# A change to a kernel

A Trainium2 kernel in raw Bass. Each change is traced through the code before it is run; then its result is given, and at the end why.

## The inputs

From the reference program:

~~~python
kernel_name = 'mk_pixart_resid_d2_seqx_r2_9dcc82'
~~~

The reference program's inputs, by name, type and shape:

~~~text
x: float32 [4, 2048, 512]
ctx_1024: float32 [4, 154, 512]
condB_tau: float32 [4]
fside_BxS2_0: float32 [4, 154]
L0_xcond_Wq: float32 [512, 512]
L0_xcond_bq: float32 [512]
L0_xcond_Wk: float32 [512, 512]
L0_xcond_bk: float32 [512]
L0_xcond_Wv: float32 [512, 512]
L0_xcond_bv: float32 [512]
L0_xcond_Wo: float32 [512, 512]
L0_xcond_bo: float32 [512]
L0_ffn_gate_weight: float32 [32, 512]
L0_ffn_gate_up_proj: float32 [32, 768, 512]
L0_ffn_down_proj: float32 [32, 512, 384]
L1_xcond_Wq: float32 [512, 512]
L1_xcond_bq: float32 [512]
L1_xcond_Wk: float32 [512, 512]
L1_xcond_bk: float32 [512]
L1_xcond_Wv: float32 [512, 512]
L1_xcond_bv: float32 [512]
L1_xcond_Wo: float32 [512, 512]
L1_xcond_bo: float32 [512]
L1_ffn_routing_token: float32 [512]
L1_ffn_light_gamma: float32 [512]
L1_ffn_light_w1: float32 [512, 256]
L1_ffn_light_b1: float32 [256]
L1_ffn_light_w2: float32 [256, 512]
L1_ffn_light_b2: float32 [512]
L1_ffn_heavy_gamma: float32 [512]
L1_ffn_heavy_w1: float32 [512, 2048]
L1_ffn_heavy_b1: float32 [2048]
L1_ffn_heavy_w2: float32 [2048, 512]
L1_ffn_heavy_b2: float32 [512]
~~~

## The kernel

This version passes the check below. Parts that the changes do not touch are left out, as marked.

~~~python
from contextlib import ExitStack
import math
import concourse.bass as bass
from concourse import mybir
F32 = mybir.dt.float32
F32R = mybir.dt.float32r
BF16 = mybir.dt.bfloat16
I32 = mybir.dt.int32
ALU = mybir.AluOpType
ACT = mybir.ActivationFunctionType
AX = mybir.AxisListType.X
P = 128
B, SEQ, D = 4, 2048, 512
NTOK = B * SEQ
KEYS = 154
KTAIL = KEYS - P
HEADS, DK = 16, 32
HG = P // DK
GROUPS = HEADS // HG
TROWS = HG * KTAIL
DC = D // P
TG = 4
GTOK = TG * P
NG = NTOK // GTOK
NT = NTOK // P
E, F, CAP, TOPK = 32, 384, 512, 8
FC = F // P
CC = CAP // P
# ... lines 29 to 31 left out
LIGHT, HEAVY = 256, 2048
HC = HEAVY // P
XW = D + E
XS = D + 4
EPS = 1e-5
UNITS = TG * GROUPS
KROWS = 3 * DK + 2
OPERAND_ALIGN = 2048
class Sems:
    def __init__(self, nc, ctx, tag, names):
        self.by = {n: nc.alloc_semaphore(f"{tag}_{n}") for n in names.split()}
# ... lines 43 to 53 left out
def product(pe, out, left, right, start, stop):
    pe.matmul(out, left[0], right[0], start=start, stop=False)
    pe.matmul(out, left[0], right[1], start=False, stop=False)
    return pe.matmul(out, left[1], right[0], start=False, stop=stop)
def rows(dram, group, width=None):
    v = dram[bass.ds(group * GTOK, GTOK), 0:width] if width else dram[bass.ds(group * GTOK, GTOK), :]
    return v.rearrange("(s p) d -> p s d", p=P)
def constants(nc, ctx, c):
    c["ident"] = ctx.enter_context(nc.sbuf_tensor("ident", [P, P], F32))
    c["ps"] = ctx.enter_context(nc.psum_tensor("ps", [P, 8, 512], F32))
    with ExitStack() as own:
        s = Sems(nc, own, "cst", "zero")
        block = own.enter_context(nc.Block())
        @block.gpsimd
        def _(pool):
            pool.memset(c["ident"][:], 0.0).then_inc(s["zero"], 1)
            pool.wait_ge(s["zero"], 1)
            pool.affine_select(out=c["ident"][:], in_=c["ident"][:], compare_op=ALU.not_equal, fill=1.0,
                               base=0, pattern=[[-1, P]], channel_multiplier=1)
def reached(engine, sem, value):
# ... lines 74 to 80 stand in the diff
    k = {}
    k["ctxT"] = context_view(c) if c else sb("ctxT", [P, DC, B, KEYS])
    k["tailT"] = sb("tailT", [P, DC, B * KTAIL])
    k["wk"], k["wv"] = c["x_turn"] if c else sb("wk", [P, DC, D]), sb("wv", [P, DC, D])
    k["bk"], k["bv"] = sb("bk", [P, DC]), sb("bv", [P, D])
    k["tau"] = sb("tau", [P, B])
    k["kf"] = sb("kf", [P, 4, 2, KEYS])
    k["high"], k["low"] = (sb(f"k_{part}", [P, B, GROUPS, KEYS], F32R) for part in ("high", "low"))
# ... lines 89 to 105 left out
        for at, rows_of in ((0, k["high"]), (DK, k["high"]), (2 * DK, k["low"])):
# ... lines 107 to 110 left out
def store_tails(sp, scr, l, k, s):
    for h in range(HG):
        sp.dma_start(scr[f"vt{l}"].rearrange("b (n h) (g e d) -> h (b n) g e d", h=HG, e=HG, d=DK)[h, :, :, h, :],
                     k["vt"][:].rearrange("n (g e d) -> n g e d", e=HG, d=DK)[:, :, h, :]).then_inc(s["stored"], 16)
KV_STORED = 16 * (2 * 3 * HG + 2 + HG)
KV_JOBS = 13
def kv_products(pe, ps, k, s, banks, freed, wk_in, ctx_in, between=None):
    pe.wait_ge(wk_in, 16)
    pe.wait_ge(ctx_in, 16)
    for j in range(KV_JOBS):
# ... lines 121 to 127 left out
        if j == KV_JOBS - 1:
            pe.wait_ge(s["tail"], 1)
# ... lines 130 to 141 left out
def key_value_phase(nc, a, scr, c):
    with ExitStack() as ctx:
        def sb(name, shape, dt=F32):
            return ctx.enter_context(nc.sbuf_tensor(f"kv_{name}", shape, dt))
# ... lines 146 to 149 left out
        ps = c["ps"]
# ... lines 151 to 185 left out
        def _(act):
            act.wait_ge(s["ctx_in"], 16)
            act.copy(k["tailT"][:].rearrange("p k (b n) -> p k b n", b=B), k["ctxT"][:, :, :, P:KEYS]).then_inc(s["tail"], 1)
        @block.vector
        def _(dve):
            dve.memset(zero[:], 0.0).then_inc(s["zeroed"], 1)
            dve.wait_ge(s["tau_in"], 32)
            dve.tensor_scalar(k["tau"][:], k["tau"][:], 1.0 / math.sqrt(DK), None, ALU.mult).then_inc(s["scaled"], 1)
            dve.wait_ge(s["scaled"], 1)
            for j in range(KV_JOBS):
                bank = j % 8
                if j == 8:
                    dve.wait_ge(s["delta_in"], 16)
                    dve.tensor_scalar(delta[:], delta[:], 1.0 / math.sqrt(DK), None, ALU.mult).then_inc(s["dscaled"], 1)
# ... lines 200 to 202 left out
                    dve.tensor_tensor(dlow[:], delta[:], dhigh[:].bitcast(F32), ALU.subtract).then_inc(s["dlow"], 1)
                    dve.wait_ge(s["wv_in"], 32)
                dve.wait_ge(s["matmul"], j + 1)
                if j < 8:
                    n, half = j % 4, j // 4
                    two = slice(2 * half, 2 * half + 2)
                    for b in (2 * half, 2 * half + 1):
                        dve.tensor_scalar(k["kf"][:, j % 2, b % 2, :], ps[:, bank, (b % 2) * KEYS:(b % 2 + 1) * KEYS],
                                          k["bk"][:, n:n + 1], k["tau"][:, b:b + 1], ALU.add, ALU.mult).then_inc(s["kf"], 1)
# ... lines 212 to 221 left out
def token_phase(nc, l, a, scr, c, x_in, x_rows):
    gate = l == 0
    with ExitStack() as ctx:
        def sb(name, shape, dt=F32):
            return ctx.enter_context(nc.sbuf_tensor(f"t{l}_{name}", shape, dt))
        def operands(name, shape):
            return [ctx.enter_context(nc.sbuf_tensor(f"t{l}_{name}_{part}", shape, F32R, align_bytes=OPERAND_ALIGN))
# ... lines 229 to 231 left out
        kst = sb("kst", [KROWS, GROUPS, HG * KEYS], F32R)
        vm, vt = sb("vm", [P, D]), sb("vt", [TROWS, D])
        x, xbo = c["x_turn"] if gate else sb("x", [P, TG, D]), sb("xbo", [P, TG, D])
        xnT, oT = operands("xnT", [P, DC, D]), operands("oT", [P, 6, D])
        qhigh, qlow = (sb(f"q_{part}", [P, 2, D], F32R) for part in ("high", "low"))
# ... lines 237 to 243 stand in the diff
        ve, rstd = sb("ve", [P, 2, TG]), sb("rstd", [P, 2, TG])
        half, eps, tick = (sb(n, [P, TG]) for n in ("half", "eps", "tick"))
        z = sb("z", [P, TG, D if gate else XS])
        if gate:
            zT = sb("zT", [P, TG, D])
            wg = sb("wg", [P, DC, E])
            part = sb("part", [P, GTOK])
            logit, top = sb("logit", [P, TG, E]), sb("top", [P, TG, TOPK])
            others, share = sb("others", [P, TG, E]), sb("share", [P, TG, E])
            weight, wsum = sb("weight", [P, 2, TG, E]), sb("wsum", [P, TG])
            sel = sb("sel", [P, 1 + TG, E], BF16)
        else:
            rt = sb("rt", [P, D])
            junk, junk2 = sb("junk", [P, D]), sb("junk2", [P, D])
            ssq, rn, score = sb("ssq", [P, TG]), sb("rn", [P, TG]), sb("score", [P, TG])
        ps = c["ps"]
        s = Sems(nc, ctx, f"t{l}",
                 "w_in wo_in wq_high wq_low wo_high wo_low k_in0 k_in1 k_in2 k_in3 v_in0 v_in1 v_in2 v_in3 x_first0 x_first1 x_first2 x_first3 x_in xbo_in ready ones x_stored z_stored "
# ... lines 262 to 268 stand in the diff
        T_BANK, A_BANK, B_BANK = 3, 6, 7
        FILL, AHEAD = (38, 2) if gate else (68, DC)
        FIRST = (T_BANK, 0, 1, 2)
        APART, BASE, SHARED = 170, (2, 854), (3, 0)
        flat = ps[:].rearrange("p b n -> p (b n)")
        STACK = 16 * 3 * HG
        PER = NG // B
# ... lines 276 to 282 left out
        OL = (23, 30, 4, 9) if gate else (17, 27, 5, 9)
        RES = (12, 16, 20, 27)
# ... lines 285 to 291 stand in the diff
        SS = (14, 17, 24, 29) if gate else (13, 21, 28, 31)
        NZ = (0, 0, 1, 1) if gate else (3, 7, 10, 13)
# ... lines 294 to 347 left out
        def _(sp):
            if not gate:
                for t in range(TG):
                    sp.dma_start(x[:, t, :], rows(x_in, 0)[:, t, :]).then_inc(s[f"x_first{t}"], 16)
# ... lines 352 to 373 left out
            def store_z(j):
                if gate:
                    sp.wait_ge(s["z"], TG * (j + 1))
                    sp.dma_start(rows(scr["xw"], j, D), z[:]).then_inc(s["z_stored"], 16)
                elif j < NG - 1:
                    sp.wait_ge(s["z"], TG * (j + 1))
                    sp.wait_ge(s["score"], j + 1)
                    sp.dma_start(rows(scr["xs"], j), z[:]).then_inc(s["z_stored"], 16)
                else:
# ... lines 383 to 386 left out
                    sp.dma_start(c["z_first"][:], rows(scr["xs"], 0)).then_inc(c["light_in"], 16)
                    sp.wait_ge(s["z"], TG * (j + 1))
                    sp.wait_ge(s["score"], j + 1)
                    sp.dma_start(rows(scr["xs"], j), c["z_last"][:]).then_inc(c["z_last_stored"], 16)
            def store_weights(j):
                sp.wait_ge(s["weighted"], j + 1)
                sp.dma_start(rows(scr["xw"], j)[:, :, D:XW], weight[:, j % 2]).then_inc(s["w_stored"], 16)
            def load_x(j):
                reached(sp, s["xnT_mm"], DC * j)
                sp.dma_start(x[:], rows(x_in, j)).then_inc(s["x_in"], 16)
            def store_x(j):
                sp.wait_ge(s["resid"], TG * (j + 1))
                sp.dma_start(rows(x_rows, j), xs[:]).then_inc(s["x_stored"], 16)
            def load_xbo(j):
                reached(sp, s["resid"], TG * j)
                sp.dma_start(xbo[:], rows(x_in, j)).then_inc(s["xbo_in"], 16)
            def first_layer(i, par, prev2, prev, cur, nxt, nxt2, before, batch):
                if i == NG:
                    sp.wait_ge(s["xnT_mm"], DC * NG)
                    sp.dma_start(x[:], a["WkT1"].rearrange("(k p) n -> p k n", p=P)).then_inc(c["key_weights_in"], 16)
                    sp.wait_ge(s["p_mm"], UNITS * NG)
# ... lines 408 to 415 stand in the diff
                    load_keys(sp, i + 1, 0)
# ... lines 417 to 429 left out
                if nxt and cur and (i + 1) % PER == 0:
                    load_values(sp, i + 1, 0)
                    load_keys(sp, i + 1, 1)
                    load_values(sp, i + 1, 1)
# ... lines 434 to 439 stand in the diff
                if cur:
# ... lines 441 to 470 left out
            sp.wait_ge(s["z_stored"], 16 * NG if gate else 16 * (NG - 1))
            sp.wait_ge(s["x_stored"], 16 * NG)
            if gate:
                store_weights(NG - 1)
                sp.wait_ge(s["w_stored"], 16 * NG)
        @block.gpsimd
        def _(pool):
# ... lines 478 to 489 left out
            def weight_low(w, raw, k, name):
                pool.tensor_tensor(w[1][:, k, :], raw[:, k, 0:D], w[0][:, k, :].bitcast(F32),
                                   ALU.subtract).then_inc(s[name], 1)
            def query_low(j, n):
                pool.wait_ge(s["q_high"], DC * j + n + 1)
                pool.tensor_tensor(qlow[:, n % 2, :], qT[:, n % 2, :], qhigh[:, n % 2, :].bitcast(F32),
# ... lines 496 to 503 stand in the diff
                    for k in range(DC):
# ... lines 505 to 507 left out
                        weight_low(wq, xs, k, "wq_low")
# ... lines 509 to 543 left out
        def _(dve):
# ... lines 545 to 553 left out
            def normed(which, kind, n, src, dst, done, tiles):
                dve.wait_ge(s[kind + "_rstd"], n + 1)
                for t in tiles:
                    dve.tensor_scalar(dst[:, t, 0:D], src[:, t, :], mv[:, which, t, 0:1],
# ... lines 558 to 564 stand in the diff
                dve.tensor_reduce(negmax[:, u, :],
                                  flat[:, at:at + HG * APART].rearrange("p (h n) -> p h n", h=HG)[:, :, 0:KEYS],
# ... lines 567 to 574 left out
            def inverse(i, v):
                dve.wait_ge(s["exped"], UNITS * i + v + 1)
                dve.reciprocal(inv[:, v, :], total[:, v, :]).then_inc(s["inv"], 1)
            def p_out(i, v):
                g, t = v // TG, v % TG
                dve.wait_ge(s["p_mm"], UNITS * i + v + 1)
                if t == 0:
                    reached(dve, s["pv"], GROUPS * i + g - 1)
                dve.tensor_copy(pTm[:, g % 2, :, t * P:(t + 1) * P],
                                ps[:, 4, :].rearrange("p (h n) -> p h n", h=HG)).then_inc(s["pTm"], 1)
            def residual(j, t):
# ... lines 586 to 589 left out
                dve.tensor_tensor(xs[:, t, :], ps[:, o_bank(j, t), :], xbo[:, t, :], ALU.add).then_inc(s["resid"], 1)
            def x_low(j, k):
                dve.wait_ge(s["xnT_high"], DC * j + k + 1)
                dve.tensor_tensor(xnT[1][:, k, :], ps[:, x_bank(j, k), :], xnT[0][:, k, :].bitcast(F32),
                                  ALU.subtract).then_inc(s["xnT_low"], 1)
            def o_low(i, par, g):
                dve.wait_ge(s["oT_high"], GROUPS * i + g + 1)
                k = o_slot(par, g)
                dve.tensor_tensor(oT[1][:, k, :], ps[:, B_BANK, :], oT[0][:, k, :].bitcast(F32),
                                  ALU.subtract).then_inc(s["oT_out"], 1)
            def z_turned(j, k):
                dve.wait_ge(s["z_mm"], DC * j + k + 1)
                if k == 0:
                    reached(dve, s["part_mm"], j)
# ... lines 604 to 610 stand in the diff
                dve.memset(tick[:], 0.0)
# ... lines 612 to 634 stand in the diff
                dve.reciprocal(wsum[:], wsum[:]).then_inc(s["inverted"], 1)
                dve.wait_ge(s["inverted"], j + 1)
                reached(dve, s["w_stored"], 16 * (j - 1))
                dve.tensor_tensor(weight[:, j % 2], share[:], wsum[:].unsqueeze(2).to_broadcast([P, TG, E]),
                                  ALU.mult).then_inc(s["weighted"], 1)
            def dot(j, t):
                reached(dve, s["dot"], TG * j + t)
                dve.tensor_tensor_reduce(out=junk[:], in0=z_of(j)[:, t, 0:D], in1=rt[:], scale=1.0,
                                         scalar=0.0, op0=ALU.mult, op1=ALU.add,
                                         accum_out=score[:, t:t + 1]).then_inc(s["dot"], 1)
            def turn(i, par, prev2, prev, cur, nxt, nxt2, before, batch):
# ... lines 646 to 648 left out
                for at in range(2 * UNITS):
# ... lines 650 to 674 left out
                            query_high(0, 1)
                    if at in QH[1:] and cur and (i, at) != (0, QH[1]):
# ... lines 677 to 684 stand in the diff
                        for t in range(TG):
                            if at == SX[t]:
# ... lines 687 to 689 left out
                        for t in range(TG):
                            if at == NX[t]:
                                normed(0, "x", i + 1, x, x, "xn", (t,))
# ... lines 693 to 705 left out
                    if prev2 and not gate:
# ... lines 707 to 710 left out
                        if at == SSQ:
                            dve.wait_ge(s["ssq"], TG * (i - 1))
                            dve.tensor_scalar(ssq[:], ssq[:], 1e-24, 1.0 / D, ALU.max, ALU.mult).then_inc(s["ssq_c"], 1)
                        if at == SCO:
                            dve.wait_ge(s["dot"], TG * (i - 1))
                            dve.tensor_copy(z_of(j)[:, :, D], score[:]).then_inc(s["score"], 1)
# ... lines 717 to 723 stand in the diff
                act.wait_ge(s["q_mm"], DC * j + n + 1)
                reached(act, s["q_low"], DC * j + n - 1)
# ... lines 726 to 731 left out
            def p_tail_out(i, g):
                act.wait_ge(s["p_mm"], UNITS * i + TG * (g + 1))
                reached(act, s["pv"], GROUPS * i + g)
                act.copy(pTt[:], ps[0:TROWS, 5, :]).then_inc(s["pTt"], 1)
            def p_out(i, v):
                g, t = v // TG, v % TG
                act.wait_ge(s["p_mm"], UNITS * i + v + 1)
                if t == 0:
                    reached(act, s["pv"], GROUPS * i + g - 1)
                act.copy(pTm[:, g % 2, :, t * P:(t + 1) * P],
                         ps[:, 4, :].rearrange("p (h n) -> p h n", h=HG)).then_inc(s["pTm"], 1)
# ... lines 743 to 755 left out
            def share_out(j):
                act.wait_ge(s["shifted"], j + 1)
                act.activation(share[:], share[:], ACT.Exp).then_inc(s["shared_out"], 1)
# ... lines 759 to 772 left out
            def turn(i, par, prev2, prev, cur, nxt, nxt2, before, batch):
# ... lines 774 to 780 left out
                for at in range(2 * UNITS):
# ... lines 782 to 784 left out
                    if at % 2 and cur:
                        act.wait_ge(s["negmax"], UNITS * i + u + 1)
                        reached(act, s["p_mm"], UNITS * i + u - 3)
# ... lines 788 to 794 stand in the diff
                        op.then_inc(s["exped"], 1)
                    for v, later in zip(PA, PL):
# ... lines 797 to 806 left out
                    if at == QO[0] and nxt:
# ... lines 808 to 810 left out
                        if not cur:
                            act.wait_ge(s["q_high"], 1)
                            for h in range(HG):
# ... lines 814 to 819 left out
                    if at in ZA and gate and prev2:
# ... lines 821 to 827 stand in the diff
                    if not gate and prev2:
# ... lines 829 to 837 left out
        def _(pe):
            ident = c["ident"]
# ... lines 840 to 843 left out
            def scores(i, u, batch):
# ... lines 845 to 848 left out
                reached(pe, s["exped"], UNITS * i + u - 1)
                for n in range(HG):
                    h = (n + 1 + SHARED[u % 2]) % HG
                    at = BASE[u % 2] + h * APART
                    if n == HG - 1:
                        reached(pe, s["shared"], UNITS * i + u)
                    mm = pe.matmul(flat[:, at:at + KEYS], stack[:, HG * (g % 2) + h, t * P:(t + 1) * P],
                                   kst[:, g, h * KEYS:(h + 1) * KEYS], start=True, stop=True)
# ... lines 857 to 869 stand in the diff
                reached(pe, s["oT_out"], GROUPS * i + g)
                pe.wait_ge(s["pTm"], UNITS * i + TG * (g + 1))
# ... lines 872 to 874 left out
                for h in range(HG):
# ... lines 876 to 893 left out
            def project(j, par, t, chunks, cur, nxt):
                if 0 in chunks:
                    if t and last(j):
                        pe.wait_ge(s["exped"], UNITS * NG)
# ... lines 898 to 914 left out
            def x_turn(j, k, prev2):
# ... lines 916 to 995 left out
def expert_slots_phase(nc, a, scr, c):
    BIG = 65536.0
    HB = 4
    with ExitStack() as ctx:
        def sb(name, shape, dt=F32):
            return ctx.enter_context(nc.sbuf_tensor(f"r_{name}", shape, dt))
# ... lines 1002 to 1010 left out
        ps = c["ps"]
# ... lines 1012 to 1096 left out
        def _(dve):
# ... lines 1098 to 1120 left out
            dve.tensor_tensor(parts[:, 1, :], base[:], parts[:, 0, :], ALU.subtract).then_inc(s["parted"], 1)
            dve.wait_ge(s["falls_mm"], 1)
            dve.tensor_copy(table[:, :, P + 2:LOOK].rearrange("t e w -> t w e"),
                            ps[0:NT + 1, HB + 1, 0:2 * E].rearrange("t (w e) -> t w e", e=E)).then_inc(s["tabled"], 1)
# ... lines 1125 to 1152 left out
def expert_phase(nc, a, scr, c):
    with ExitStack() as ctx:
        def sb(name, shape, dt=F32):
            return ctx.enter_context(nc.sbuf_tensor(f"e_{name}", shape, dt))
        def operands(name, shape, q=""):
            return [ctx.enter_context(nc.sbuf_tensor(f"e_{name}_{part}{q}", shape, F32R, align_bytes=OPERAND_ALIGN))
# ... lines 1159 to 1165 left out
        idx = [sb(f"idx{q}", [P, CC], I32) for q in range(2)]
        put_idx = sb("put_idx", [P, CC], I32)
# ... lines 1168 to 1174 stand in the diff
        one, tick = sb("one", [P, 1]), sb("tick", [P, 2, CC + 3])
        ps = c["ps"]
        s = Sems(nc, ctx, "e", "ready wgu_in wd_in idx put_idx gathered0 gathered1 scattered x_mm x_high xT weight gu_mm silu "
                               "hot look_mm rel off rel2 off2 le rank row ranked h h_high hT d_mm y wgu_high wgu_low wd_high wd_low")
        block = ctx.enter_context(nc.Block())
        def turns(engine, body):
            body(0, True, False, (True, True))
            with engine.Fori(1, E // 2 - 2) as j:
# ... lines 1183 to 1192 left out
        def _(sp):
# ... lines 1194 to 1201 left out
            def turn(j, first, last, ahead):
# ... lines 1203 to 1205 left out
                else:
                    sp.wait_ge(s["x_mm"], DC * (E - 1))
                    sp.wait_ge(s["weight"], E - 1)
# ... lines 1209 to 1212 left out
        def _(pool):
# ... lines 1214 to 1217 left out
            def gather(e, q, first):
                if not first:
                    pool.wait_ge(s["x_mm"], DC * (e - 1))
                    pool.wait_ge(s["weight"], e - 1)
# ... lines 1222 to 1379 left out
        def _(pe):
# ... lines 1381 to 1405 left out
            def expert(e, q, first, last, ahead):
                pe.wait_ge(s["wgu_low"], DC * e + DC)
                pe.wait_ge(s["xT"], DC * e + DC)
                for f in range(FC):
# ... lines 1410 to 1414 left out
                    for part in range(2):
                        for k in range(DC):
                            col = part * F + f * P
# ... lines 1418 to 1448 left out
def mixed_phase(nc, a, scr, c, out):
    LC = LIGHT // P
    R = P // B
    C = SEQ // R
    LOGK = math.log(EFF_K)
    SIZES, CLIP = (7,) * 7, 20.0
    ROUNDS = len(SIZES)
# ... lines 1456 to 1460 left out
    with ExitStack() as ctx:
        def sb(name, shape, dt=F32):
            return ctx.enter_context(nc.sbuf_tensor(f"l_{name}", shape, dt))
        def operands(name, shape):
            return [ctx.enter_context(nc.sbuf_tensor(f"l_{name}_{part}", shape, F32R, align_bytes=OPERAND_ALIGN))
# ... lines 1466 to 1469 left out
        z, xs = [c["z_first"], sb("z1", [P, TG, XS])], [sb("xs0", [P, TG, D]), c["x_sum"]]
        zT = operands("zT", [P, DC, GTOK])
        h = sb("h", [P, LC, GTOK])
        hT = operands("hT", [P, LC, GTOK])
        flat = sb("flat", [NT, P])
        sco, sbv, ex, kept = (sb(n, [P, C]) for n in ("sco", "sbv", "ex", "kept"))
        top, smax, na, shift, above, part, cap, lse = (sb(n, [P, 1]) for n in ("top", "smax", "na", "shift", "above",
                                                                               "part", "cap", "lse"))
        ones, wide, wideT, share = sb("ones", [P, R]), sb("wide", [P, 1, R]), sb("wideT", [P, 1, R]), sb("share", [P, C])
        u, below, equal, run, sel, pos, plain = (sb(n, [P, C]) for n in ("u", "below", "equal", "run", "sel", "pos",
# ... lines 1480 to 1485 left out
        same, before = sb("same", [P, P]), sb("before", [P, R])
        prior = sb("prior", [P, R])
        pick = sb("pick", [P, B, P])
        batch = sb("batch", [P, B])
        row, col = sb("row", [P, 1]), sb("col", [P, C])
# ... lines 1491 to 1495 left out
        ps = c["ps"]
# ... lines 1497 to 1503 left out
        FOUND_AT = 14
# ... lines 1505 to 1586 left out
        def _(dve):
# ... lines 1588 to 1597 left out
            def shifted(i):
# ... lines 1599 to 1603 left out
                dve.tensor_scalar(sbv[:], sco[:], shift[:], CLIP, ALU.subtract, ALU.min).then_inc(s["shifted"], 1)
                yield
                dve.tensor_scalar(above[:], na[:], shift[:], CLIP, ALU.subtract, ALU.min).then_inc(s["shifted"], 1)
# ... lines 1607 to 1746 left out
            def advance(count):
                for _ in range(count):
                    next(chain)
            dve.wait_ge(s["flat_mm"], 1)
            dve.tensor_copy(flat[:], ps[0:NT, SIDE, 0:P]).then_inc(s["flat"], 1)
# ... lines 1752 to 1765 left out
            for k in range(DC):
                dve.tensor_scalar(w1_in[:, k, :], w1_in[:, k, :], gam[:, k:k + 1], None,
                                  ALU.mult).then_inc(s["w1g"], 1)
# ... lines 1769 to 1771 left out
            dve.tensor_tensor(w1[1][:], w1_in[:], w1[0][:].bitcast(F32), ALU.subtract).then_inc(s["w_low"], 1)
            def z_low(n, k):
                if n == NG:
                    return
                dve.wait_ge(s["z_high"], DC * n + k + 1)
                dve.tensor_tensor(zT[1][:, k, :], ps[:, (DC * n + k) % 3, :], zT[0][:, k, :].bitcast(F32),
                                  ALU.subtract).then_inc(s["z_low"], 1)
            def split_h(n, f):
                dve.wait_ge(s["h_high"], LC * n + f + 1)
                dve.tensor_tensor(hT[1][:, f, :], h[:, f, :], hT[0][:, f, :].bitcast(F32),
                                  ALU.subtract).then_inc(s["hT"], 1)
# ... lines 1783 to 1789 stand in the diff
            advance(2 + 3)
            dve.wait_ge(s["w_in"], W_IN)
            high_of(dve, w2[0][:], w2_in[:]).then_inc(s["w_high"], 1)
            dve.wait_ge(s["w_high"], 2)
# ... lines 1794 to 1825 stand in the diff
                result(n, 3)
# ... lines 1827 to 1829 left out
        def _(act):
# ... lines 1831 to 1835 left out
            def exponentials(i):
                act.wait_ge(s["shifted"], 2 * i + 2)
                act.activation(ex[:], sbv[:], ACT.Exp).then_inc(s["exped"], 1)
                act.activation(cap[:], above[:], ACT.Exp).then_inc(s["exped"], 1)
# ... lines 1840 to 1847 left out
            for n in range(NG):
                for f in range(LC):
                    act.wait_ge(s["h_mm"], LC * n + f + 1)
                    reached(act, s["hT"], LC * n)
                    act.activation(h[:, f, :], ps[:, 4 + f, :], ACT.Gelu, bias=b1[:, f:f + 1]).then_inc(s["h"], 1)
                    act.wait_ge(s["h"], LC * n + f + 1)
                    reached(act, s["y_mm"], TG * n)
                    act.copy(hT[0][:, f, :], h[:, f, :]).then_inc(s["h_high"], 1)
# ... lines 1856 to 1863 left out
        def _(pe):
            pe.transpose(ps[0:NT, SIDE, 0:P], c["scores"][:], c["ident"][:]).then_inc(s["flat_mm"], 1)
            def z_turn(n, k):
# ... lines 1867 to 1873 left out
                reached(pe, s["z_low"], DC * n + k - 2)
                for t in range(TG):
                    mm = pe.transpose(ps[:, (DC * n + k) % 3, t * P:(t + 1) * P], z[n % 2][:, t, k * P:(k + 1) * P], c["ident"][:])
                mm.then_inc(s["z_mm"], 1)
# ... lines 1878 to 1893 stand in the diff
            def found_rows():
# ... lines 1895 to 1906 left out
            for n in range(NG):
# ... lines 1908 to 1911 left out
                if n == FOUND_AT:
                    found_rows()
# ... lines 1914 to 1928 stand in the diff
                    pe.wait_ge(s["na"], ROUNDS)
                    for b in range(B):
                        mm = pe.matmul(ps[:, SIDE, b:b + 1], pick[:, b, :], na[:], start=True, stop=True)
                    mm.then_inc(s["na_mm"], 1)
def heavy_phase(nc, a, scr, c, out):
    RING = 3
    with ExitStack() as ctx:
        def sb(name, shape, dt=F32):
            return ctx.enter_context(nc.sbuf_tensor(f"h_{name}", shape, dt))
# ... lines 1938 to 1943 left out
        hT = [sb(f"hT_{part}", [P, 2, CAP], F32R) for part in ("high", "low")]
        y = [sb(f"y{q}", [P, CC, D]) for q in range(2)]
        val, ex, rest, one = (sb(n, [P, 2, CC]) for n in ("val", "ex", "rest", "one"))
        ps = c["ps"]
# ... lines 1948 to 1956 left out
        def _(pool):
# ... lines 1958 to 1966 left out
            def low(m):
                f = m % HC
                pool.wait_ge(s["w_high"], 2 * m + 1)
                pool.tensor_tensor(w1[1][:, m % RING], c["hw1"][:, :, f * P:(f + 1) * P],
                                   w1[0][:, m % RING].bitcast(F32), ALU.subtract).then_inc(s["w1"], 1)
# ... lines 1972 to 2073 left out
        def _(pe):
# ... lines 2075 to 2086 left out
            def batch(b, j, q):
# ... lines 2088 to 2099 left out
                for f in range(HC):
# ... lines 2101 to 2106 left out
                    pe.wait_ge(s["hT"], HC * b + f + 1)
# ... lines 2108 to 2115 left out
def build(nc, a, out):
    scr = {}
    for l in range(2):
        scr[f"kst{l}"] = nc.dram_tensor(f"kst{l}_dram", (B, KROWS, HEADS * KEYS), F32).ap()
        scr[f"vm{l}"] = nc.dram_tensor(f"vm{l}_dram", (B, P, D), F32).ap()
        scr[f"vt{l}"] = nc.dram_tensor(f"vt{l}_dram", (B, TROWS, D), F32).ap()
    scr["x1"] = nc.dram_tensor("x1_dram", (NTOK + CAP, D), F32).ap()
    scr["xw"] = nc.dram_tensor("xw_dram", (NTOK + CAP, XW), F32).ap()
    scr["xs"] = nc.dram_tensor("xs_dram", (NTOK, XS), F32).ap()
    scr["scores"] = nc.dram_tensor("scores_dram", (NTOK,), F32).ap()
    with ExitStack() as ctx:
# ... lines 2127 to 2130 left out
        for name in ("second_wq_in", "last_light_stored"):
            c[name] = ctx.enter_context(nc.semaphore(name))
        with ExitStack() as part:
            def keep(name, shape, dt=F32):
                c[name] = part.enter_context(nc.sbuf_tensor(f"c_{name}", shape, dt))
            keep("expert_rows", [P, E * CC], I32)
# ... lines 2137 to 2143 stand in the diff
                    c["x_first"] = [early.enter_context(nc.semaphore(f"first_x{t}_in")) for t in range(TG)]
                    c["wq_first"] = early.enter_context(nc.semaphore("first_wq_in"))
                    key_value_phase(nc, a, scr, c)
                    token_phase(nc, 0, a, scr, c, a["x"], scr["x1"])
                for name, shape, dt in (("table", [NT + 1, E, LOOK], BF16), ("base", [NT + 1, E], F32),
# ... lines 2149 to 2153 left out
        with ExitStack() as part:
# ... lines 2155 to 2161 left out
            c["z_last_stored"] = part.enter_context(nc.semaphore("last_rows_stored"))
            c["light_in"] = part.enter_context(nc.semaphore("light_inputs_in"))
# ... lines 2164 to 2172 left out
            c["xh0_in"] = part.enter_context(nc.semaphore("heavy_first_rows_in"))
            c["hw_in"] = part.enter_context(nc.semaphore("heavy_weights_in"))
# ... lines 2175 to 2209 left out
~~~

## The check

Each version is built for the chip and then run in the instruction-level simulator with its race detector on. The run must end, and the outputs must be finite and agree with the reference within bounds. A version can fail by a data race, a semaphore race, a deadlock, NaN or inf, wrong values, a read of memory that it has not written, or a refusal by the build. The simulator fills memory that was never written with NaN and refuses most reads of bytes that still belong to an earlier tile. The race detector takes semaphore waits and drains, with what follows from them, as order. Queue order serves between TensorE's matmuls and transposes, except in the row-tile case below; on another engine it does not order a compute instruction's write after an earlier compute instruction's read, whatever the distance. It also counts as data races, when nothing orders them, two engines on one PSUM bank and 32-partition quadrant, reads included; two matmuls from different row tiles of one tiling mode into one bank and quadrant; and two Pool instructions in which different Q7 cores both read or both write the same 16 partitions, the cores being counted from each operand's start partition. A wait on an engine's compute instruction covers its earlier compute instructions. Most reads of SBUF or PSUM bytes last written under another tensor's name are refused, padding included.

## Change 1, to the kernel above

~~~diff
--- before.py
+++ after.py
@@ -74,7 +74,7 @@
     if not (isinstance(value, int) and value <= 0):
         engine.wait_ge(sem, value)
 def context_view(c):
-    return c["pr"][:].rearrange("p k n h -> p (k n h)").rearrange("p (k b n) -> p k b n", k=DC, b=B)
+    return c["pr"][:].rearrange("p k h n -> p (k h n)").rearrange("p (k b n) -> p k b n", k=DC, b=B)
 def kv_tables(nc, ctx, tag, c=None):
     def sb(name, shape, dt=F32):
         return ctx.enter_context(nc.sbuf_tensor(f"{tag}_{name}", shape, dt))
@@ -237,7 +237,8 @@
         qT = sb("qT", [P, 2, D])
         stack = sb("stack", [KROWS, 2 * HG, D], F32R)
         xs = c["x_sum"]
-        pr = c["pr"] if gate else sb("pr", [P, 4, KEYS, HG])
+        pr = c["pr"] if gate else sb("pr", [P, 4, HG, KEYS])
+        tails = sb("tails", [P, 4, TROWS])
         pTm, pTt = sb("pTm", [P, 2, HG, D]), sb("pTt", [TROWS, D])
         negmax, total, inv = (sb(n, [P, UNITS, HG]) for n in ("negmax", "total", "inv"))
         stat, mv = sb("stat", [P, 2, TG, 6]), sb("mv", [P, 2, TG, 2])
@@ -262,7 +263,7 @@
                  "stacked0 stacked1 stacked2 stacked3 x_stats x_mv x_ve x_rstd xn xbo xnT_mm xnT_high xnT_low "
                  "q_mm q_out q_high q_low scored negmax shared exped inv normed p_mm pTm pTt pv oT_high oT_out proj resid "
                  "s_stats s_mv s_ve s_rstd xl z z_mm zT_dve zT_act side_mm top "
-                 "others shifted shared_out picked stepped chosen summed inverted weighted w_stored "
+                 "others shifted shared_out picked stepped carried chosen summed inverted weighted w_stored "
                  "ssq ssq_c rn score dot part_mm part logit")
         block = ctx.enter_context(nc.Block())
         W_IN = 16 * 3
@@ -285,7 +286,7 @@
         XL = (14, 15, 19, 22) if gate else (15, 18, 19, 21)
         ZD = (4, 11)
         QH = (25, 1, 10, 15) if gate else (23, 2, 8, 15)
-        LOG, WTS = 31, 6
+        LOG, WTS, WEX = 31, (8, 13, 18, 26), 15
         LOWEST = -2.0 ** 127
         SX = (0, 1, 1, 5) if gate else (0, 1, 3, 4)
         NX = (7, 7, 7, 7) if gate else (6, 7, 8, 11)
@@ -408,8 +409,6 @@
                     sp.dma_start(context_view(c), a["ctxT"]).then_inc(c["context_in"], 16)
                 if cur:
                     stack_up(i, 1)
-                if 0 <= i - 3:
-                    store_weights(i - 3)
                 if prev and cur and i % PER == 0:
                     load_keys(sp, i, 3)
                 if nxt and cur and (i + 1) % PER == 0:
@@ -434,6 +433,8 @@
                     load_keys(sp, i + 1, 2)
                 if cur:
                     load_xbo(i)
+                if 0 <= i - 3:
+                    store_weights(i - 3)
                 if prev:
                     store_x(i - 1)
             def second_layer(i, par, prev2, prev, cur, nxt, nxt2, before, batch):
@@ -496,8 +497,11 @@
                                    ALU.subtract).then_inc(s["q_low"], 1)
             def normalize(i, v):
                 reached(pool, s["inv"], UNITS * i + v + 1)
-                p = pr[:, v % 4]
-                pool.tensor_tensor(p, p, inv[:, v, :].unsqueeze(1).to_broadcast([P, KEYS, HG]),
+                main, tail = pr[:, v % 4, :, 0:P], pr[:, v % 4, :, P:KEYS]
+                pool.tensor_tensor(main, main, inv[:, v, :].unsqueeze(2).to_broadcast([P, HG, P]),
+                                   ALU.mult).then_inc(s["normed"], 1)
+                pool.tensor_tensor(tails[:, v % 4, :].rearrange("p (n h) -> p h n", h=HG), tail,
+                                   inv[:, v, :].unsqueeze(2).to_broadcast([P, HG, KTAIL]),
                                    ALU.mult).then_inc(s["normed"], 1)
             def turn(i, par, prev2, prev, cur, nxt, nxt2, before, batch):
                 if isinstance(i, int) and i == -1:
@@ -558,7 +562,7 @@
                                       rstd[:, which, t:t + 1], ALU.subtract, ALU.mult).then_inc(s[done], 1)
             if gate:
                 dve.memset(tick[:], 0.0).then_inc(s["logit"], 1)
-                dve.memset(sel[:, 0, :], 0.0).then_inc(s["picked"], 1)
+                dve.memset(sel[:, 0, :], 0.0).then_inc(s["stepped"], 1)
             def maximum(i, u):
                 dve.wait_ge(s["scored"], UNITS * i + u + 1)
                 at = BASE[u % 2]
@@ -604,7 +608,7 @@
                 dve.tensor_copy(zT[:, k, :], ps[:, z_bank(j, k), :]).then_inc(s["zT_dve"], 1)
             def logits(j):
                 dve.wait_ge(s["side_mm"], j + 1)
-                reached(dve, s["picked"], 2 * j + 1 if j else 0)
+                reached(dve, s["picked"], j)
                 dve.tensor_reduce(logit[:], ps[:, T_BANK, :].rearrange("p (t k e) -> p t e k", k=DC, e=E),
                                   AX, ALU.add).then_inc(s["logit"], 1)
                 dve.wait_ge(s["logit"], j + 2)
@@ -612,23 +616,26 @@
                 for t in range(TG):
                     op = dve.max(top[:, t, :], logit[:, t, :])
                 op.then_inc(s["top"], 1)
+            def mark(j):
                 dve.wait_ge(s["top"], j + 1)
-                reached(dve, s["chosen"], j)
-                dve.tensor_tensor(share[:], logit[:], top[:, :, 0].unsqueeze(2).to_broadcast([P, TG, E]),
-                                  ALU.subtract).then_inc(s["shifted"], 1)
                 for t in range(TG):
                     op = dve.match_replace(others[:, t, :], top[:, t, :], logit[:, t, :], LOWEST)
                 op.then_inc(s["others"], 1)
+            def pick(j):
+                dve.wait_ge(s["top"], j + 1)
+                dve.tensor_tensor(share[:], logit[:], top[:, :, 0].unsqueeze(2).to_broadcast([P, TG, E]),
+                                  ALU.subtract).then_inc(s["shifted"], 1)
                 dve.wait_ge(s["others"], j + 1)
                 dve.tensor_tensor(sel[:, 1:1 + TG, :], others[:], logit[:], ALU.not_equal).then_inc(s["picked"], 1)
-                dve.wait_ge(s["picked"], 2 * j + 2)
+            def step(j):
+                dve.wait_ge(s["picked"], j + 1)
                 dve.tensor_tensor(c["step_up"][:, TG * j:TG * j + TG, :], sel[:, 1:1 + TG, :], sel[:, 0:TG, :],
                                   ALU.subtract).then_inc(s["stepped"], 1)
-            def weights(j):
                 dve.wait_ge(s["shared_out"], j + 1)
                 dve.tensor_tensor(share[:], share[:], sel[:, 1:1 + TG, :], ALU.mult).then_inc(s["chosen"], 1)
-                dve.wait_ge(s["stepped"], j + 1)
-                dve.tensor_copy(sel[:, 0, :], sel[:, TG, :]).then_inc(s["picked"], 1)
+                dve.wait_ge(s["stepped"], j + 2)
+                dve.tensor_copy(sel[:, 0, :], sel[:, TG, :]).then_inc(s["carried"], 1)
+            def weights(j):
                 dve.wait_ge(s["chosen"], j + 1)
                 dve.tensor_reduce(wsum[:], share[:], AX, ALU.add).then_inc(s["summed"], 1)
                 dve.wait_ge(s["summed"], j + 1)
@@ -677,8 +684,10 @@
                         query_high(i, QH.index(at))
                     if at == LOG and gate and prev2:
                         logits(j)
-                    if at == WTS and gate and 0 <= j - 1:
-                        weights(j - 1)
+                    if gate and 0 <= j - 1:
+                        for when, piece in zip(WTS, (mark, pick, step, weights)):
+                            if at == when:
+                                piece(j - 1)
                     if nxt:
                         if at == SX[0] and cur:
                             dve.wait_ge(s["x_in"], 16 * (i + 1))
@@ -717,7 +726,8 @@
                             dve.tensor_copy(c["scores"][:, bass.ds(j * TG, TG)], score[:])
             unrolled(turn)
             if gate:
-                weights(NG - 1)
+                for piece in (mark, pick, step, weights):
+                    piece(NG - 1)
         @block.scalar
         def _(act):
             def query_out(j, n):
@@ -788,7 +798,7 @@
                         for n in range(HG):
                             h = (n + SHARED[u % 2]) % HG
                             col = BASE[u % 2] + h * APART
-                            op = act.activation(pr[:, u % 4, :, h], flat[:, col:col + KEYS], ACT.Exp,
+                            op = act.activation(pr[:, u % 4, h, :], flat[:, col:col + KEYS], ACT.Exp,
                                                 bias=negmax[:, u, h:h + 1], accum_out=total[:, u, h:h + 1])
                             if n == 0:
                                 op.then_inc(s["shared"], 1)
@@ -821,7 +831,7 @@
                         z_turned(j, 2 * ZA.index(at) + 1)
                     if at == PART and gate and prev2:
                         part_out(j)
-                    if at == WTS - 3 and gate and 0 <= j - 1:
+                    if at == WEX and gate and 0 <= j - 1:
                         share_out(j - 1)
                     if at in SQ and not gate and prev2:
                         square(j, SQ.index(at))
@@ -857,13 +867,13 @@
                 mm.then_inc(s["scored"], 1)
             def p_transposes(i, v):
                 g, t = v // TG, v % TG
-                pe.wait_ge(s["normed"], UNITS * i + v + 1)
+                pe.wait_ge(s["normed"], 2 * (UNITS * i + v + 1))
                 reached(pe, s["pTm"], UNITS * i + v)
                 if t == 0:
                     reached(pe, s["pTt"], GROUPS * i + g)
                 for h in range(HG):
-                    pe.transpose(ps[:, 4, h * P:(h + 1) * P], pr[:, v % 4, 0:P, h], ident[:])
-                pe.transpose(ps[0:TROWS, 5, t * P:(t + 1) * P], pr[:, v % 4, P:KEYS, :].rearrange("p n h -> p (n h)"),
+                    pe.transpose(ps[:, 4, h * P:(h + 1) * P], pr[:, v % 4, h, 0:P], ident[:])
+                pe.transpose(ps[0:TROWS, 5, t * P:(t + 1) * P], tails[:, v % 4, :],
                              ident[:]).then_inc(s["p_mm"], 1)
             def values(i, g, batch):
                 pe.wait_ge(s[f"v_in{g}"], 32 * batch + 32)
@@ -1168,7 +1178,7 @@
         xe = [c["wide_rows"], sb("xe1", [P, CC, XW])]
         xT = [operands("xT", [P, DC, CAP], q) for q in range(2)]
         weight = [sb(f"weight{q}", [P, CC]) for q in range(2)]
-        y = [c["x_turn"][:], c["pr"][:].rearrange("p k n h -> p (k n h)")[:, 0:CC * D].rearrange("p (n d) -> p n d", d=D)]
+        y = [c["x_turn"][:], c["pr"][:].rearrange("p k h n -> p (k h n)")[:, 0:CC * D].rearrange("p (n d) -> p n d", d=D)]
         sig = sb("sig", [P, 2, CAP])
         h = sb("h", [P, CAP])
         hT = operands("hT", [P, FC, CAP])
@@ -1783,7 +1793,7 @@
             def result(n, t):
                 dve.wait_ge(s["y_mm"], TG * n + t + 1)
                 dve.wait_ge(s["xb2"], TG * n + t + 1)
-                dve.tensor_tensor(xs[n % 2][:, t, :], ps[:, 6 + t % 2, :], xs[n % 2][:, t, :],
+                dve.tensor_tensor(xs[n % 2][:, t, :], ps[:, 4 + t, :], xs[n % 2][:, t, :],
                                   ALU.add).then_inc(s["y"], 1)
             for k in range(DC):
                 z_low(0, k)
@@ -1794,32 +1804,32 @@
             dve.tensor_tensor(w2[1][:], w2_in[:], w2[0][:].bitcast(F32), ALU.subtract).then_inc(s["w_low"], 1)
             def paces(n):
                 if n < ROUNDS:
-                    return 6, 4, 1, 1, 1, 0, 1, 0, 0, 4 if n + 1 < ROUNDS else 1
+                    return 8, 4, 0, 0, 0, 2, 0, 0, 0, 4 if n + 1 < ROUNDS else 1
                 if n < FOUND_AT - 3:
-                    return 6, 4, 2, 1, 1, 1, 1, 0, 0, 1
+                    return 8, 5, 1, 0, 0, 2, 0, 0, 0, 1
                 if n == FOUND_AT - 3:
-                    return 8, 7, 2, 2, 1, 1, 1, 1, 0, 0
+                    return 11, 7, 1, 0, 0, 3, 0, 0, 0, 1
                 if n < FOUND_AT:
-                    return 3, 1, 0, 0, 0, 0, 0, 0, 0, 1
-                return 0, 1 if n == FOUND_AT else 0, 0, 0, 0, 0, 0, 0, 0, 0
+                    return 3, 1, 0, 0, 0, 1, 0, 0, 0, 0
+                return 0, 0, 1 if n == FOUND_AT else 0, 0, 0, 0, 0, 0, 0, 0
             for n in range(NG):
                 pace = paces(n)
                 advance(pace[0])
                 split_h(n, 0)
                 advance(pace[1])
+                split_h(n, 1)
+                advance(pace[2])
                 z_low(n + 1, 0)
-                advance(pace[2])
-                split_h(n, 1)
                 advance(pace[3])
                 z_low(n + 1, 1)
                 advance(pace[4])
                 z_low(n + 1, 2)
                 advance(pace[5])
+                z_low(n + 1, 3)
+                advance(pace[6])
                 result(n, 0)
-                advance(pace[6])
+                advance(pace[7])
                 result(n, 1)
-                advance(pace[7])
-                z_low(n + 1, 3)
                 advance(pace[8])
                 result(n, 2)
                 advance(pace[9])
@@ -1878,16 +1888,19 @@
             def inner(n, f):
                 if f == 0:
                     pe.wait_ge(s["z_low"], DC * (n + 1))
-                reached(pe, s["h"], LC * (n - 1) + f + 1)
+                reached(pe, s["y"], TG * (n - 1) + f + 1 if n else 0)
                 for k in range(DC):
                     mm = product(pe, ps[:, 4 + f, :], [w[:, k, f * P:(f + 1) * P] for w in w1],
                                  [v[:, k, :] for v in zT], k == 0, k == DC - 1)
                 mm.then_inc(s["h_mm"], 1)
             def outer(n, t, f):
-                if f == 0:
-                    reached(pe, s["y"], TG * n + t - 1)
-                pe.wait_ge(s["hT"], LC * n + f + 1)
-                mm = product(pe, ps[:, 6 + t % 2, :], [v[:, f, t * P:(t + 1) * P] for v in hT],
+                if f == 0 and t < 2:
+                    pe.wait_ge(s["h"], LC * n + t + 1)
+                elif f == 0:
+                    reached(pe, s["y"], TG * (n - 1) + t + 1)
+                if t == 0:
+                    pe.wait_ge(s["hT"], LC * n + f + 1)
+                mm = product(pe, ps[:, 4 + t, :], [v[:, f, t * P:(t + 1) * P] for v in hT],
                              [w[:, f, :] for w in w2], f == 0, f == LC - 1)
                 if f == LC - 1:
                     mm.then_inc(s["y_mm"], 1)
@@ -1914,15 +1927,11 @@
                 z_turn(n + 1, 0)
                 z_turn(n + 1, 1)
                 z_turn(n + 1, 2)
-                outer(n, 0, 0)
-                outer(n, 1, 0)
+                for t in range(TG):
+                    outer(n, t, 0)
                 z_turn(n + 1, 3)
-                outer(n, 0, 1)
-                outer(n, 1, 1)
-                outer(n, 2, 0)
-                outer(n, 3, 0)
-                outer(n, 2, 1)
-                outer(n, 3, 1)
+                for t in range(TG):
+                    outer(n, t, 1)
                 if n == ROUNDS:
                     pe.wait_ge(s["made"], MADE)
                     pe.wait_ge(s["flat"], 1)
@@ -2137,7 +2146,7 @@
             with ExitStack() as gating:
                 c["step_up"] = gating.enter_context(nc.sbuf_tensor("c_step_up", [P, NT, E], BF16))
                 c["x_turn"] = gating.enter_context(nc.sbuf_tensor("c_x_turn", [P, TG, D], F32))
-                c["pr"] = gating.enter_context(nc.sbuf_tensor("c_pr", [P, 4, KEYS, HG], F32))
+                c["pr"] = gating.enter_context(nc.sbuf_tensor("c_pr", [P, 4, HG, KEYS], F32))
                 c["key_weights_in"], c["context_in"] = (gating.enter_context(nc.semaphore(n)) for n in
                                                         ("second_key_weights_in", "second_context_in"))
                 with ExitStack() as early:
~~~

### Trace

1. Hunks in order.
   - `context_view` and `pr` go to [P,4,HG,KEYS].
   - `tails` [P,4,104] is added.
   - Semaphore `carried` is added, and the `sel` memset now increments `stepped`.
   - `WTS` becomes slots (8,13,18,26), and `WEX` is 15.
   - SP's `store_weights(i - 3)` moves after `load_xbo(i)`.
   - Pool `normalize` is two instructions with two `normed` increments, and PE's wait is doubled.
   - Gating is split into `mark`, `pick`, `step` and `weights`.
   - `exp` and the transposes use the new layout, as does the expert `y` view.
   - In the mixed phase, results go to banks 4+t, paces and DVE order change, PE waits change, and the `outer` calls are reordered.

2. Shapes. `pr` holds 4*4*154 = 2464 floats and the context view needs DC*B*KEYS = 2464. The expert view takes 2048 of them. The tail transpose used to see (n h); the new Pool output view is `"p (n h) -> p h n"`, so element n*4+h keeps its place. Its input is [P,104] and its output `ps[0:TROWS, 5, ...]`, 104 partitions by 128. These agree.

3. Are `tails` slots reused too early? Unit v=4 writes slot 0, last read by transpose v=0. Pool waits `inv`, which follows `exped`, and ACT's exp for u=4 waits `reached(act, s["p_mm"], UNITS * i + u - 3)`, i.e. 1. So transpose 0 is complete before Pool gets there. In the other direction, ACT overwriting `pr` slot 0 needs Pool's tail read of unit 0 to be done. PE waited `normed` >= 2 before p_mm 1, and 2 covers both instructions. At the last unit of i=15 the wait is 2*256 = 512, the total. Both Pool instructions start at partition 0, so each core keeps its own 16 partitions. Their outputs are disjoint: main columns 0:128, and `tails`. The operands are SBUF, which GpSimd may use.

4. Space: `tails` adds 1664 bytes per partition. The printed layer 0 tensors come to roughly 158 KB of about 208 KiB; the total cannot be formed with parts left out. One more semaphore is small.

5. Gating semaphores, j=0: the memset gives `stepped` 1. `pick(0)` gives `picked` 1, and `step(0)` waits 1. Its subtraction raises `stepped` to 2, and the carry waits `j + 2` = 2. j=1: `picked` 2, `stepped` 3, carry waits 3. j=15: 16 and 17. The memset of `sel[:, 0]` precedes `pick(0)` on DVE, so the wait on `picked` covers it.

6. `carried` is never waited on in the printed lines. Can `pick(j+1)` overwrite `sel[:, TG]` while the carry reads it, or `step(j+1)` read a stale `sel[:, 0]`? `weights(j)` issues the `wsum` reduction after the carry and then does `dve.wait_ge(s["summed"], j + 1)`. A wait on a later DVE instruction covers earlier ones, so the carry has finished before `weights(j)` ends. The chosen multiply's read of `sel` is covered by the `chosen` wait.

7. `share`: `pick(j)` writes it after `weights(j-1)` read it in the `weighted` multiply, and the removed `reached(chosen, j)` might matter. `pick(j)` first waits `top` >= j+1, whose increment sits on a DVE instruction later than that multiply. ACT's Exp waits `shifted`, and the multiply waits `shared_out`. `others` gets the same cover: `mark(j)` waits `top`, later than `pick(j-1)`. `logit` is rewritten by `logits(j)` after `picked` >= j, covering `mark` and `pick` of j-1. `top` is rewritten after `logit` >= j+2, later still.

8. Slots: `logits(j)` runs at 31 of turn j+2. Pieces for j follow in turn j+3 at 8, 13, 18 and 26, before the next 31. ACT's `share_out` at 15 waits DVE's 13, and DVE's 18 waits ACT's 15. The rings point forward unless a DVE slot up to 13 needs ACT beyond 15. Printed entries such as `QH` show no such demand; many slot constants are left out. After the turns DVE runs all four pieces for j=15. ACT's matching final `share_out` lies in omitted lines and was already needed by the old final `weights`.

9. Could moving `store_weights(i - 3)` stall SP? It waits for `weighted` i-2, DVE slot 26 of turn i. But `load_xbo(i)` directly before it already waits `resid` TG*i, which is residual(i-1, 3) at `RES` slot 27. So the moved wait adds nothing. Buffer `weight[:, j % 2]` is guarded by `reached(dve, s["w_stored"], 16 * (j - 1))`. At j=2 that is 16, store 0, issued two turns' work earlier. Two stores could be outstanding there before the change too, with the same producers and counts, so no new meeting of increments is introduced.

10. Mixed-phase banks: `inner` f=0,1 writes 4,5 and `outer` t=0..3 writes 4..7. `outer(n,0,0)` overwrites bank 4 after `h` >= 2n+1, `outer(n,1,0)` bank 5 after 2n+2, so Gelu has read them. Banks 6,7 wait `y` >= 4(n-1)+t+1: n=0 is skipped; n=1 gives 3 and 4. `inner(n+1, f)` waits `y` >= 4n+f+1, the result's read of bank 4+f. Its dropped `h` wait is implied by PE's own earlier wait in `outer`. Four accumulation groups are open at once but in four banks, so no `first_mm` clears another's bits (the Trainium skill, PSUM page). The second halves wait `hT` 2n+2 at t=0, and that covers the later t on the same engine.

11. Does DVE's new order cycle? `z_low(n+1,3)` now precedes every result. It needs `z_turn(n+1,3)`, behind `outer(n,t,0)`, which needs only results of n-1, `h` 2n+2 and `hT` 2n+1. `z_turn(n+1,3)` waits `z_low` 4(n+1)+1, i.e. `z_low(n+1,0)`, already earlier on DVE. `split_h(n,1)` needs `h_high`, whose ACT copy waits `y_mm` 4n. No cycle. `hT` is rewritten only behind `y_mm` 4n, all four groups.

12. Chain totals per turn: n<6: 18 old, 18 new; n=6: 15, 15; n=7..10: 17, 17; n=11: 23, 23; n=12,13: 5, 5; n=14: 1, 1. No StopIteration from a changed total. At n=7 PE issues `na_mm` after its last `outer`. The old PE needed result(7,1), behind 16 steps, so any `na_mm` wait is step 17 or later. The new order puts 16 steps before `z_low(8,3)` and step 17 between `result(7,2)` and `result(7,3)`, and the new `outer` waits for no result of turn 7, so the matmul can be reached. ACT's f loop does not wait for DVE's same-turn split, so eight early steps do not hold it. `found_rows` and its banks are left out.

13. Weighing: no fault closes against printed lines. The riskiest new access is `pick` writing `sel` after the unawaited carry, closed by `dve.wait_ge(s["summed"], j + 1)`. Next is `outer` into banks 4 and 5, closed by `pe.wait_ge(s["h"], LC * n + t + 1)`. The remaining risk is in omitted slots, banks and space. The forecast is a pass.

Verdict before the run: it passes the check (chance of passing: 80 in 100).

### Result

The version failed with a semaphore race.

~~~text
SemaphoreRace: DVE (I-5757) waits for semaphore $185 t0_w_stored >= 224, which can be met by SP (I-1499) (incremented it to 224) and also by SP (I-1505) (incremented it to 240): on hardware the wait may pass after either.
~~~

## Trying a fix

DVE's wait for `t0_w_stored` >= 224 is `16 * (j - 1)` with j = 15, the closing `weights(NG - 1)`. It counts stores 0 to 13. Store 13 makes 224 and store 14 makes 240; both are SP's. Store 14 waits only for `weighted` >= 15, and `weights(14)` waited for `w_stored` >= 208, so neither printed wait orders store 14 behind store 13's completion. The change put store 13 last in turn 16 but for `store_x(15)`. At the old place a DMA issued later in that turn, whose completion was awaited, likely supplied the order; those lines are left out. Each store needs its predecessor's completion before issue. A wait inside `store_weights` serves every turn and the closing call, and keeps the moved slot. `store_weights` is the only printed issuer.

~~~diff
--- before.py
+++ after.py
@@ -392,4 +392,5 @@
             def store_weights(j):
                 sp.wait_ge(s["weighted"], j + 1)
+                reached(sp, s["w_stored"], 16 * j)
                 sp.dma_start(rows(scr["xw"], j)[:, :, D:XW], weight[:, j % 2]).then_inc(s["w_stored"], 16)
             def load_x(j):
~~~

Before store j, SP now waits for exactly the 16 * j increments of stores 0 to j - 1. No further store can be in flight at that wait, and store 14 is ordered after 224, so DVE's count is safe. The awaited DMA needs no later engine work, so no ring arises; at j = 0 `reached` emits nothing. Space is unchanged. The main risk is a second fault in the mixed phase, whose banks and paces changed as well and partly rest on left-out lines. Chance of passing: 72 in 100.

The patched version passed the check.

The pass confirms that ordering each store behind the one before removes the race; the patched version was not run on a chip. It cures the fault and gives up the overlap of two stores of `weight`. "Each store needs its predecessor's completion before issue" is too strong: a semaphore for each slot of `weight` would also do. What the old place supplied was a guess at left-out lines, which the run does not test.

## Why change 1 failed

An increment that a wait did not count is safe when it is ordered after the wait, or after the increments that the wait counted. The Trainium skill's DMA page gives the reason: up to 16 engines finish a DMA separately, so two in flight on one semaphore blur its count. What protected these lines before the change is not printed. A chip could be harmed: DVE could overwrite slot 1 while the earlier store still reads it.

The trace in hindsight. Step 9 went wrong. It noted "Two stores could be outstanding there before the change too" and closed with "so no new meeting of increments is introduced". It took equal producers and counts for equal ordering, although the change moved both the store and the `weights` call, and it tried only j=2, not the last trips.

The same step said the moved wait "adds nothing" because `load_xbo(i)` precedes it. That call is under `if cur:`, so it does not guard the draining turns 16 and 17, where stores 13 and 14 are made. Step 13 then ranked `sel` and the PSUM banks as the riskiest places and dropped this one.

To carry over. When a change moves a DMA store or the compute that waits for it, and several stores share one completion semaphore, check on every trip, the last ones included, that the next store is issued only after the awaited one is known complete, or only after the wait itself. A wait one store behind can be ambiguous otherwise.
